# A change to a kernel

A Trainium2 kernel in raw Bass. Each change is traced through the code before it is run; then its result is given, and at the end why.

## The inputs

From the reference program:

~~~python
kernel_name = 'mk_cond_seq_d2_seqx_r4_4ecc62'
~~~

The reference program's inputs, by name, type and shape:

~~~text
x: float32 [16, 256, 256]
cond_1024: float32 [16, 256]
mask_BxS_bf1: bool [16, 256]
L0_cond_w_proj: float32 [512, 256]
L0_cond_b_proj: float32 [512]
L0_cond_rms_weight: float32 [256]
L1_cond_wq: float32 [256, 256]
L1_cond_bq: float32 [256]
L1_cond_wk: float32 [256, 256]
L1_cond_bk: float32 [256]
L1_cond_wv: float32 [256, 256]
L1_cond_bv: float32 [256]
L1_cond_wo: float32 [256, 256]
L1_cond_bo: float32 [256]
L1_cond_ln1_g: float32 [256]
L1_cond_ln1_b: float32 [256]
L1_cond_ada1_w: float32 [256, 512]
L1_cond_ada1_b: float32 [512]
L1_cond_ln2_g: float32 [256]
L1_cond_ln2_b: float32 [256]
L1_cond_ada2_w: float32 [256, 512]
L1_cond_ada2_b: float32 [512]
L1_cond_ff_w1: float32 [256, 1024]
L1_cond_ff_b1: float32 [1024]
L1_cond_ff_w2: float32 [1024, 256]
L1_cond_ff_b2: float32 [256]
~~~

## The kernel

This version passes the check below. Parts that the changes do not touch are left out, as marked.

~~~python
from contextlib import ExitStack
import numpy as np
import concourse.bass as bass
from concourse import mybir
F32 = mybir.dt.float32
F32R = mybir.dt.float32r
U8 = mybir.dt.uint8
ACT = mybir.ActivationFunctionType
ALU = mybir.AluOpType
AX = mybir.AxisListType
P = 128
NB, SEQ, D = 16, 256, 256
NH, HD = 16, 16
FF = 1024
NT = SEQ // P
KD = D // P
MF = FF // P
PAIRS = NH // 2
QUADS = NH // 4
STK = 64
VW = 32
EPS_RMS, EPS_LN, EPS_Q = 1e-6, 1e-5, 1e-5
ROUND = 1.5 * 2.0 ** 23
MASKED = 1e30
V_G, V_B, V_ADA, V_BV, V_F1, V_SPLIT, V_SEL = 0, 4, 8, 16, 18, 26, 27
V_ONE = V_SEL + NB
V_N = V_ONE + 1
R_QK, R_O, R_F, R_N = 0, 2 * D, 3 * D, 4 * D
SETUP_COND = 10
SETUP_WSUM = SETUP_COND + 1
SETUP_WQ = SETUP_WSUM + 2 * KD + 7
SETUP_EMB = SETUP_WQ + 4
SETUP_AFF = SETUP_EMB + 4
SETUP_ALL = SETUP_AFF + 6
PE_CT, PE_SUM, PE_EMB, PE_ADA, PE_BIAS = 1, 2, 3, 4, 5
def build(nc, x_in, cond, cond_t, mask, wproj_t, rows48, vecs, bias_row, rope, ident_in,
          wqkv_in, wo_in, ada1_in, ada2_in, w1_in, w2_in, out):
    with ExitStack() as ctx:
        def sb(name, shape, dt=F32):
            return ctx.enter_context(nc.sbuf_tensor(name, shape, dt))
        def pb(name, shape):
            return ctx.enter_context(nc.psum_tensor(name, shape, F32))
        def sem(name):
            return ctx.enter_context(nc.semaphore(name))
        X = sb("X", [P, NB * NT, D])
        wqkv = sb("wqkv", [P, 2, KD, 3 * D], F32R)
        wo = sb("wo", [P, 2, KD, D], F32R)
        w2 = sb("w2", [P, 2, MF, D], F32R)
        w1_raw = sb("w1_raw", [P, KD, FF])
        vec = sb("vec", [P, V_N])
        rope_sb = sb("rope_sb", [P, 2, NT, HD])
        ident = sb("ident", [P, P])
# ... lines 53 to 61 left out
        cqT = sb("cqT", [P, KD, 48])
        w_st = sb("w_st", [P, 4])
        r16 = sb("r16", [48, 3 * D])
        emb_r = sb("emb_r", [48, 2 * D], F32R)
        sel_b = sb("sel_b", [48, P], F32R)
        aff = sb("aff", [P, 2, 2 * KD, NB])
        aff_s = sb("aff_s", [P, 2, 2 * KD, NB])
        ss = sb("ss", [P, NT])
        ss2 = sb("ss2", [P, NT])
        rin = sb("rin", [P, NT])
        sq_junk = sb("sq_junk", [P, NT, D])
        bn = sb("bn", [P, NT, 6])
        mv = sb("mv", [P, NT, 2])
        var2 = sb("var2", [P, NT])
        rstd = sb("rstd", [P, NT])
        neg_half = sb("neg_half", [P, NT])
        eps_rms = sb("eps_rms", [P, NT])
        eps_ln = sb("eps_ln", [P, NT])
        wait_pad = sb("wait_pad", [P, 1])
        xh = sb("xh", [P, NT, D])
        hf = sb("hf", [P, KD, SEQ])
        hT = sb("hT", [P, 2, 2, KD, SEQ], F32R)
        rot = sb("rot", [P, NT, 2, 2 * D])
        qk = sb("qk", [P, NT, 2 * D])
        tok = sb("tok", [P, NT, 2, NH, STK], F32R)
        qst = sb("qst", [P, 2, PAIRS, SEQ], F32R)
        kst = sb("kst", [P, 2, PAIRS, SEQ], F32R)
        val = sb("val", [P, 2, NT, NH, VW])
        nmax = sb("nmax", [P, 2, NT, P])
        mrow = sb("mrow", [P, SEQ], F32R)
        prob = sb("prob", [P, 2, 4, NT, SEQ])
# ... lines 93 to 95 left out
        on = sb("on", [P, KD, SEQ])
# ... lines 97 to 99 left out
        mixed = nc.dram_tensor("mixed", (2, QUADS, P, SEQ), F32, kind="Internal").ap()
        rsums = nc.dram_tensor("rsums", (2, NH, SEQ), F32, kind="Internal").ap()
        prob_flat = prob[:].rearrange("p u h t n -> p (u h t n)")
        wp, wpq = (prob_flat[:, u * KD * 2 * D:(u + 1) * KD * 2 * D].rearrange("p (k n) -> p k n", k=KD) for u in range(2))
        ada_sb = [prob_flat[:, u * KD * 2 * D:(u + 1) * KD * 2 * D].rearrange("p (k n) -> p k n", k=KD) for u in (2, 3)]
        c16, cq16 = on[0:NB, 0, :], on[0:NB, 1, :]
        bv_cols = onf[:].rearrange("p k n -> p (k n)")[:, 0:KD * P].rearrange("p (k n) -> p k n", k=KD)
        emb, emb_h = xh[0:48].rearrange("p t n -> p (t n)"), onT[0:48, 0].rearrange("p k n -> p (k n)")
# ... lines 108 to 110 left out
        wqkv_raw = rot_flat[:, 0:KD * 3 * D].rearrange("p (k n) -> p k n", k=KD)
        wo_raw = rot_flat[:, KD * 3 * D:KD * 4 * D].rearrange("p (k n) -> p k n", k=KD)
        w2_raw = oT[:].rearrange("p u g n -> p (u g n)").rearrange("p (m n) -> p m n", m=MF)
        w1 = tok[:].rearrange("p t a h s -> p (t a h s)").rearrange("p (a k n) -> p a k n", a=2, k=KD)
        g_f = [src.rearrange("p (u m n) -> p u m n", u=2, m=2)[:, u] for src in (
            qk[:].rearrange("p t n -> p (t n)"), rot_flat[:, 2 * NT * D:4 * NT * D]) for u in range(2)]
        g_h, g_l = qst, kst
        yout = rot_flat[:, 0:2 * NT * D].rearrange("p (u t n) -> p u t n", u=2, t=NT)
        s1 = pb("s1", [P, 2, NT, SEQ])
        s2 = pb("s2", [P, 2, NT, SEQ])
        po = pb("po", [P, 2 * SEQ])
        mb = [pb(f"mb{i}", [P, 512]) for i in range(3)]
        ld = {k: sem("ld_" + k) for k in ("wp", "c16", "ident", "ada", "small", "wqkv", "w2", "w1")}
        x_loaded = [sem("x_loaded0"), sem("x_loaded1")]
        zeroed = sem("zeroed")
        dve_setup = sem("dve_setup")
        act_setup = sem("act_setup")
        pool_setup = sem("pool_setup")
        bias_ready, bo_added, b2_added = sem("bias_ready"), sem("bo_added"), sem("b2_added")
        pe_setup = sem("pe_setup")
        squared, rin_s, rin_ready, scaled, x1_ready = (sem(n) for n in ("squared", "rin_s", "rin_ready", "scaled", "x1_ready"))
        bn_s, mv_ready, rstd_s, rstd_ready, xh_ready = (sem(n) for n in ("bn_s", "mv_ready", "rstd_s", "rstd_ready", "xh_ready"))
        sel_ready, ab_done = sem("sel_ready"), sem("ab_done")
        xt_done, h_f, h_hi, hT_ready = (sem(n) for n in ("xt_done", "h_f", "h_hi", "hT_ready"))
        qk_done, rotated, summed, hi_ready, tok_ready = (sem(n) for n in ("qk_done", "rotated", "summed", "hi_ready", "tok_ready"))
        tq_done = [sem("tq_done0"), sem("tq_done1")]
        stk_ready = [sem("stk_ready0"), sem("stk_ready1")]
# ... lines 138 to 150 left out
        def ff_bank(m):
            return (s1, s2)[m // 4][:, m // 2 % 2, m % 2, :]
        def wait(eng, s, value):
            if not isinstance(value, int) or value > 0:
                eng.wait_ge(s, value)
        def pipeline(eng, iteration):
            for b in range(-3, 2):
                iteration(b, b % 2, b // 2)
            with eng.Fori(0, (NB - 5) // 2) as i:
                for u in range(2):
                    iteration(i * 2 + (2 + u), u, i + 1)
            for b in range(2 + (NB - 5) // 2 * 2, NB):
                iteration(b, b % 2, b // 2)
        def live(b):
            return not isinstance(b, int) or 0 <= b < NB
        def first(b):
            return isinstance(b, int) and b == -3
        def last(b):
            return isinstance(b, int) and b == NB - 1
        def feed_forward(eng, iteration):
            for n in range(1, 4):
                iteration(n, n % 2, n // 2)
            with eng.Fori(0, (NB - 5) // 2) as i:
                for u in range(2):
                    iteration(i * 2 + (4 + u), u, i + 2)
            for n in range(4 + (NB - 5) // 2 * 2, NB + 1):
                iteration(n, n % 2, n // 2)
        block = ctx.enter_context(nc.Block())
        def by(s, per, n):
            return lambda batch: (s, batch * per + n)
        USES = [(0, 1, by(stk_ready[1], 4, 1)), (1, 1, by(stk_ready[1], 4, 2)),
# ... lines 182 to 192 left out
        def bank(k):
            return mb[USES[k][0]]
        def bank_free(eng, b, k):
            m = USES[k][0]
            while True:
                b, k = (b, k - 1) if k else (b - 1, len(USES) - 1)
                if isinstance(b, int) and b < -3:
                    return
                if USES[k][0] == m and live(b + USES[k][1]):
                    break
            s, value = USES[k][2](b + USES[k][1])
            wait(eng, s, value)
        @block.sync
        def _(sp):
            sp.dma_start(c16, cond).then_inc(ld["c16"], 16)
            sp.dma_start(wp, wproj_t.rearrange("(k p) n -> p k n", p=P)).then_inc(ld["wp"], 16)
            sp.dma_start(ident[:], ident_in).then_inc(ld["ident"], 16)
            sp.dma_start(condT[:], cond_t.rearrange("(k p) n -> p k n", p=P)).then_inc(ld["ada"], 16)
            for n, a in enumerate((ada1_in, ada2_in)):
                sp.dma_start(ada_sb[n], a.rearrange("(k p) n -> p k n", p=P)).then_inc(ld["ada"], 16)
            sp.dma_start(r16[:], rows48).then_inc(ld["small"], 16)
            sp.dma_start(vec[:], vecs).then_inc(ld["small"], 16)
            sp.dma_start(rope_sb[:], rope).then_inc(ld["small"], 16)
            sp.dma_start(mask_u8[:], mask).then_inc(ld["small"], 16)
            sp.wait_ge(zeroed, 1)
            sp.dma_start(brow[0:1, :], bias_row).then_inc(ld["small"], 16)
            sp.dma_start(brow[32:33, :], bias_row).then_inc(ld["small"], 16)
            def load_x(b, par):
                sp.dma_start(X[:, bass.ds(b * NT, NT), :],
                             x_in[bass.ds(b * SEQ, SEQ), :].rearrange("(t p) n -> p t n", p=P)).then_inc(x_loaded[par], 16)
            load_x(0, 0)
            sp.dma_start(wqkv_raw, wqkv_in.rearrange("(k p) n -> p k n", p=P)).then_inc(ld["wqkv"], 16)
            load_x(1, 1)
            sp.dma_start(wo_raw, wo_in.rearrange("(k p) n -> p k n", p=P)).then_inc(ld["wqkv"], 16)
            sp.dma_start(w2_raw, w2_in.rearrange("(m p) n -> p m n", p=P)).then_inc(ld["w2"], 16)
            for b in (2, 3):
                sp.wait_ge(x_loaded[b % 2], 16)
                load_x(b, b % 2)
            sp.dma_start(w1_raw[:], w1_in.rearrange("(k p) n -> p k n", p=P)).then_inc(ld["w1"], 16)
            def maxima_to_stacks(par, u):
                for j in range(2):
                    sp.dma_start(qst[STK * j:STK * j + 1, par, 4 * u:4 * u + 4, :].bitcast(F32),
                                 mrow[32 * u + 4 * j:32 * u + 4 * j + 4, :].bitcast(F32)).then_inc(max_in[u], 16)
            def put_mixed(n, par, c):
                if live(n):
                    wait(sp, ot_ready, 4 * n + 2 * c + 2)
                    sp.dma_start(mixed[par, 2 * c:2 * c + 2].rearrange("g p n -> p g n"),
                                 oT[:, par, 2 * c:2 * c + 2, :]).then_inc(mix_put[c], 16)
                    for g in (2 * c, 2 * c + 1):
                        sp.dma_start(sums[32 * g:32 * g + 32, :], oT[HD:P:VW, par, g, :]).then_inc(sums_in, 16)
            def get_mixed(n, par, c):
                if live(n):
                    wait(sp, mix_put[c], 16 * (n + 1))
                    wait(sp, on_f, n)
                    rows = mixed[par, 2 * c:2 * c + 2].rearrange("g (j r) n -> (g j) r n", r=VW)
                    sp.dma_start(on[:, c, :], rows[:, 0:HD, :]).then_inc(mix_in[c], 16)
            def put_rsum(n, par):
                if live(n):
                    wait(sp, rsum_ready, n + 1)
                    sp.dma_start(rsums[par].rearrange("h (k n) -> (h k) n", k=8), rsum[:]).then_inc(rsum_put, 16)
            def get_rsum(n, par):
                if live(n):
                    wait(sp, rsum_put, 16 * (n + 1))
                    for c in range(KD):
                        rows = rsums[par, 8 * c:8 * c + 8].rearrange("h (o n) -> h o n", o=1)
                        sp.dma_start(rbc[:, c, :], rows.to_broadcast([8, HD, SEQ])).then_inc(rsum_in, 16)
            def iteration(b, par, hb):
                put_mixed(b - 1, 1 - par, 1)
# ... lines 261 to 279 left out
            def store(n, par, hn):
                if live(n - 1):
                    wait(sp, y_ready, n)
                    sp.dma_start(out[bass.ds((n - 1) * SEQ, SEQ), :].rearrange("(t p) n -> p t n", p=P),
                                 yout[:, 1 - par]).then_inc(stored[1 - par], 16)
            feed_forward(sp, store)
            for s in stored:
                sp.wait_ge(s, 16 * NB // 2)
        @block.gpsimd
        def _(pool):
            g = nc.gpsimd
            g.memset(brow, 0.0).then_inc(zeroed, 1)
            g.memset(cqT[:], 0.0).then_inc(zeroed, 1)
            g.memset(all_ones[:], 1.0).then_inc(zeroed, 1)
            g.memset(neg_half[:], -0.5).then_inc(zeroed, 1)
            g.memset(eps_rms[:], EPS_RMS).then_inc(zeroed, 1)
            g.memset(eps_ln[:], EPS_LN).then_inc(zeroed, 1)
            g.memset(nmax[:], 0.0).then_inc(zeroed, 1)
            g.memset(tok[:].bitcast(F32), 0.0).then_inc(zeroed, 1)
            g.memset(val[:], 0.0).then_inc(zeroed, 1)
            pool.wait_ge(zeroed, 9)
            g.memset(tok[:, :, 0, :, 1:2].bitcast(F32), 1.0).then_inc(zeroed, 1)
            g.memset(tok[:, :, 1, :, 0:1].bitcast(F32), 1.0).then_inc(zeroed, 1)
            pool.wait_ge(zeroed, 11)
            def on_lower(n):
                if live(n):
                    wait(pool, on_hi, n + 1)
                    g.tensor_tensor(onT[:, 1], onf[:], onT[:, 0].bitcast(F32), ALU.subtract).then_inc(ont_ready, 1)
            def iteration(b, par, hb):
                f, s, l = b + 2, b + 1, b + 3
                def inverse_rms():
                    if live(l):
                        wait(pool, squared, l + 1)
                        g.tensor_tensor(ss2[:], ss[:], eps_rms[:], ALU.add).then_inc(rin_s, 1)
                        wait(pool, rin_s, l + 1)
                        wait(pool, scaled, l)
                        g.tensor_tensor(rin[:], ss2[:], neg_half[:, 0:NT], ALU.pow).then_inc(rin_ready, 1)
                if live(l):
                    wait(pool, ab_done, l)
                    g.tensor_copy(sel_b[:], vec[0:48, bass.ds(l + V_SEL, 1)].to_broadcast([48, P])).then_inc(sel_ready, 1)
                if first(b):
                    inverse_rms()
                if live(f):
                    wait(pool, h_hi, f + 1)
                    g.tensor_tensor(hT[:, par, 1], hf[:], hT[:, par, 0].bitcast(F32), ALU.subtract).then_inc(hT_ready, 1)
                def add_bo():
                    if live(f):
                        if isinstance(f, int) and f == 0:
                            pool.wait_ge(bias_ready, 1)
                        wait(pool, xh_ready, f + 1)
                        x1 = X[:, bass.ds(f * NT, NT), :]
                        g.tensor_tensor(x1, x1, bias_sb[:, 0:1, :].to_broadcast([P, NT, D]), ALU.add).then_inc(bo_added, 1)
                early = isinstance(b, int) and b < 0
                if not early:
                    add_bo()
                if not first(b):
                    inverse_rms()
                def add(t):
                    if live(f):
                        wait(pool, rotated, 2 * f + t + 1)
                        wait(pool, hi_ready, 2 * (f - 1) + t + 1)
                        g.tensor_tensor(qk[:, t, :], rot[:, t, 0, :], rot[:, t, 1, :], ALU.add).then_inc(summed, 1)
                if live(s):
                    wait(pool, pv_done, 4 * b)
                    for t in range(NT):
                        m = g.tensor_copy(val[:, 1 - par, t, :, HD:HD + 1],
                                          mask_f[:, bass.ds(s, 1), t:t + 1].to_broadcast([P, NH, 1]))
                    m.then_inc(vmask_ready, 1)
                add(0)
                add(1)
                if first(b):
                    for n, (w, raw) in enumerate(((wqkv[:], wqkv_raw), (wo[:], wo_raw), (w2[:], w2_raw))):
                        pool.wait_ge(act_setup, n + 1)
                        g.tensor_tensor(w[:, 1], raw, w[:, 0].bitcast(F32), ALU.subtract).then_inc(pool_setup, 1)
                def lower(t):
                    if live(f):
                        wait(pool, hi_ready, 2 * f + t + 1)
                        slots = tok[:, t].rearrange("p a h (s e) -> p a h s e", e=HD)
                        src = qk[:, t, :].rearrange("p (a h e) -> p a h e", a=2, e=HD)
                        g.tensor_tensor(slots[:, 0, :, 3, :], src[:, 0], slots[:, 0, :, 1, :].bitcast(F32), ALU.subtract)
                        g.tensor_tensor(slots[:, 1, :, 2, :], src[:, 1], slots[:, 1, :, 1, :].bitcast(F32), ALU.subtract)
                        g.tensor_copy(slots[:, 1, :, 0, 1:2],
                                      mask_b[:, bass.ds(f, 1), t:t + 1].to_broadcast([P, NH, 1])).then_inc(tok_ready, 1)
                lower(0)
                lower(1)
                if live(l):
                    wait(pool, mv_ready, l + 1)
                    g.tensor_tensor(var2[:], mv[:, :, 1], eps_ln[:], ALU.add).then_inc(rstd_s, 1)
                    wait(pool, rstd_s, l + 1)
                    wait(pool, xh_ready, l)
                    g.tensor_tensor(rstd[:], var2[:], neg_half[:], ALU.pow).then_inc(rstd_ready, 1)
                if early:
                    add_bo()
                if last(b):
                    rstd2(0)
                    pool.wait_ge(act_setup, 4)
                    g.tensor_tensor(w1[:, 1], w1_raw[:], w1[:, 0].bitcast(F32), ALU.subtract).then_inc(pool_setup, 1)
                    h2_lower(0, 0)
                on_lower(b - 1)
                if last(b):
                    rstd2(1)
            pool.wait_ge(ld["small"], 16 * 6)
            def rstd2(n):
                if live(n):
                    wait(pool, mv2_ready, n + 1)
                    g.tensor_tensor(var2[:], mv[:, :, 1], eps_ln[:], ALU.add).then_inc(rstd2_s, 1)
                    wait(pool, rstd2_s, n + 1)
                    wait(pool, xh2_ready, n)
                    g.tensor_tensor(rstd[:], var2[:], neg_half[:], ALU.pow).then_inc(rstd2_ready, 1)
            def h2_lower(n, par):
                if live(n):
                    wait(pool, h2_hi, n + 1)
                    g.tensor_tensor(hT[:, par, 1], hf[:], hT[:, par, 0].bitcast(F32), ALU.subtract).then_inc(h2T_ready, 1)
            def g_lower(n, par, i):
                if live(n):
                    wait(pool, g_hi, 4 * n + i + 1)
                    m = slice(2 * i, 2 * i + 2)
                    g.tensor_tensor(g_l[:, par, m, :], g_f[i], g_h[:, par, m, :].bitcast(F32), ALU.subtract).then_inc(g_ready, 1)
            def add_b2(n):
                if live(n):
                    wait(pool, xh2_ready, n + 1)
                    x2 = X[:, bass.ds(n * NT, NT), :]
                    g.tensor_tensor(x2, x2, bias_sb[:, 1:2, :].to_broadcast([P, NT, D]), ALU.add).then_inc(b2_added, 1)
            def ff_iteration(n, par, hn):
                rstd2(n + 1)
                g_lower(n, par, 0)
                g_lower(n, par, 1)
                h2_lower(n + 1, 1 - par)
                g_lower(n, par, 2)
                add_b2(n - 1)
                g_lower(n, par, 3)
# ... lines 411 to 419 left out
        def _(act):
            def exp(b, p):
                if live(b):
                    wait(act, s2_done, 8 * b + p + 1)
                    if p % 2 == 0:
                        wait(act, pv_done, 4 * b + p // 2 - 1)
                    nc.scalar.activation(prob[:, (p // 2) % 2, 2 * (p % 2):2 * (p % 2) + 2].rearrange("p j t n -> p (j t n)"),
                                         s2[:].rearrange("p j t n -> p (j t n)"), ACT.Exp,
                                         scale=1.0 / float(np.sqrt(HD))).then_inc(exped, 1)
            def mix_out(b, par, g):
                if live(b):
                    wait(act, pv_done, 4 * b + g + 1)
                    if g == 0:
                        for put in mix_put:
                            wait(act, put, 16 * (b - 1))
                        wait(act, sums_in, 16 * QUADS * (b - 1))
                    nc.scalar.copy(oT[:, par, g, :], po[:, 0:SEQ]).then_inc(ot_ready, 1)
            def stack(n, par, u, w):
                if live(n):
                    t, keys = w // 2, w % 2
                    src = bank((U_STK0, U_STK1)[u][w])[:].rearrange("p (i n) -> p i n", i=4)
                    wait(act, tq_done[u], 4 * n + w + 1)
                    wait(act, s2_done, 8 * (n - 2) + 4 * (u + 1))
                    nc.scalar.copy((qst, kst)[keys][:, par, 4 * u:4 * u + 4, t * P:(t + 1) * P], src).then_inc(stk_ready[u], 1)
            def hi(f, t):
                if live(f):
                    wait(act, summed, 2 * f + t + 1)
                    wait(act, tq_done[1], 4 * (f - 1) + 2 * t + 2)
                    slots = tok[:, t].rearrange("p a h (s e) -> p a h s e", e=HD)
                    src = qk[:, t, :].rearrange("p (a h o e) -> p a h o e", a=2, o=1, e=HD)
                    nc.scalar.copy(slots[:, 0, :, 1:3, :], src[:, 0].to_broadcast([P, NH, 2, HD]))
                    nc.scalar.copy(slots[:, 1, :, 1:4:2, :],
                                   src[:, 1].to_broadcast([P, NH, 2, HD])).then_inc(hi_ready, 1)
            def affine2(n, src):
                if live(n):
                    wait(act, xt2_done, n + 1)
                    wait(act, h2T_ready, n)
                    for k in range(KD):
                        a = nc.scalar.activation(hf[:, k, :], src[:, k * SEQ:(k + 1) * SEQ], ACT.Identity,
                                                 bias=aff[:, 1, KD + k, bass.ds(n, 1)], scale=aff[:, 0, KD + k, bass.ds(n, 1)])
                    a.then_inc(h2_f, 1)
            def gelu(n, i):
                if live(n):
                    wait(act, f1_done, 4 * n + i + 1)
                    wait(act, g_ready, 4 * (n - 1) + i + 1)
                    for u in range(2):
                        m = 2 * i + u
                        a = nc.scalar.activation(g_f[i][:, u, :], ff_bank(m), ACT.Gelu, bias=vec[:, V_F1 + m:V_F1 + m + 1])
                    a.then_inc(gelued, 1)
            def ff_iteration(n, par, hn):
                gelu(n, 0)
                gelu(n, 1)
                affine2(n + 1, mb[1])
                gelu(n, 2)
                gelu(n, 3)
            def iteration(b, par, hb):
                f, s, l = b + 2, b + 1, b + 3
                if isinstance(b, int) and b == 0:
                    act.wait_ge(pool_setup, 3)
                exp(b, 0)
                mix_out(b - 1, 1 - par, 3)
                stack(s, 1 - par, 1, 0)
                stack(s, 1 - par, 1, 1)
                exp(b, 1)
                stack(s, 1 - par, 1, 2)
                stack(s, 1 - par, 1, 3)
                if live(l):
                    wait(act, x_loaded[1 - par], (hb + 2 + par) * 16)
                    wait(act, rin_ready, l)
                    for t in range(NT):
                        q = nc.scalar.activation(sq_junk[:, t, :], X[:, bass.ds(l * NT + t, 1), :].rearrange("p o n -> p (o n)"),
                                                 ACT.Square, scale=1.0 / float(np.sqrt(D)), accum_out=ss[:, t:t + 1])
                    q.then_inc(squared, 1)
                if first(b):
                    act.wait_ge(ld["wqkv"], 32)
                    nc.scalar.copy(wqkv[:, 0], wqkv_raw).then_inc(act_setup, 1)
                    nc.scalar.copy(wo[:, 0], wo_raw).then_inc(act_setup, 1)
                    act.wait_ge(ld["w2"], 16)
                    nc.scalar.copy(w2[:, 0], w2_raw).then_inc(act_setup, 1)
                    act.wait_ge(dve_setup, SETUP_AFF)
                exp(b, 2)
                if last(b):
                    affine2(0, x2_bank0)
                exp(b, 3)
                mix_out(b, par, 0)
                hi(f, 0)
                exp(b, 4)
                hi(f, 1)
                exp(b, 5)
                mix_out(b, par, 1)
                stack(f, par, 0, 0)
                stack(f, par, 0, 1)
# ... lines 512 to 516 left out
                if last(b + 1):
                    act.wait_ge(ld["w1"], 16)
                    act.wait_ge(tq_done[1], 4 * NB)
                    nc.scalar.copy(w1[:, 0], w1_raw[:]).then_inc(act_setup, 1)
                if last(b):
                    act.wait_ge(summed, 2 * NB)
                    act.wait_ge(tok_ready, 2 * NB)
                if live(l):
                    wait(act, xt_done, l + 1)
                    wait(act, hT_ready, l)
                    for k in range(KD):
                        a = nc.scalar.activation(hf[:, k, :], bank(U_XT)[:, k * SEQ:(k + 1) * SEQ], ACT.Identity,
                                                 bias=aff[:, 1, k, bass.ds(l, 1)], scale=aff[:, 0, k, bass.ds(l, 1)])
                    a.then_inc(h_f, 1)
            pipeline(act, iteration)
            affine2(1, mb[1])
            mix_out(NB - 1, 1, 3)
            gelu(0, 0)
            gelu(0, 1)
            gelu(0, 2)
            gelu(0, 3)
            feed_forward(act, ff_iteration)
        @block.vector
        def _(dve):
            v = nc.vector
            count = [0]
            def step(ins):
                count[0] += 1
                ins.then_inc(dve_setup, 1)
                dve.wait_ge(dve_setup, count[0])
            dve.wait_ge(ld["c16"], 16)
            step(v.tensor_reduce(c_st[:, 0:1], c16, AX.X, ALU.max, apply_absolute_value=True))
            step(v.tensor_scalar(c_st[:, 0:1], c_st[:, 0:1], EPS_Q, None, ALU.max))
# ... lines 550 to 557 left out
            assert count[0] == SETUP_COND
            dve.wait_ge(ld["wp"], 16)
            step(v.tensor_reduce(w_st[:, 0:1], wp, AX.XY, ALU.add, apply_absolute_value=True))
            assert count[0] == SETUP_WSUM
            dve.wait_ge(pe_setup, PE_CT)
            dve.wait_ge(zeroed, 3)
            for k in range(KD):
                for o in (0, 32):
                    step(v.tensor_copy(cqT[:, k, o:o + NB], mb[0][:, k * NB:(k + 1) * NB]))
            dve.wait_ge(pe_setup, PE_SUM)
            step(v.tensor_scalar(w_st[:, 1:2], mb[1][:, 0:1], 1.0 / (2 * D * D), EPS_Q, ALU.mult, ALU.max))
            step(v.reciprocal(w_st[:, 2:3], w_st[:, 1:2]))
            step(v.tensor_scalar(wpq, wp, w_st[:, 2:3], ROUND, ALU.mult, ALU.add))
            step(v.tensor_scalar(wpq, wpq, ROUND, 1.0, ALU.subtract, ALU.min))
            step(v.tensor_scalar(wpq, wpq, -1.0, w_st[:, 1:2], ALU.max, ALU.mult))
            step(v.tensor_tensor(wpq, wpq, wp, ALU.subtract))
            step(v.tensor_tensor(wpq, wpq, wp, ALU.add))
            assert count[0] == SETUP_WQ
            dve.wait_ge(ld["small"], 16 * 6)
            dve.wait_ge(pe_setup, PE_EMB)
            step(v.tensor_tensor(emb, mb[2][0:48, :], r16[:, 0:2 * D], ALU.add))
            step(v.scalar_tensor_tensor(out=emb[:, 0:D], in0=emb[:, 0:D], scalar=1.0, in1=r16[:, 2 * D:3 * D],
                                        op0=ALU.add, op1=ALU.mult))
            step(v.tensor_copy(emb_h, emb))
            step(v.scalar_tensor_tensor(out=emb_r[:], in0=emb_h.bitcast(F32), scalar=vec[0:48, V_SPLIT:V_SPLIT + 1], in1=emb,
                                        op0=ALU.mult, op1=ALU.add))
            assert count[0] == SETUP_EMB
            dve.wait_ge(pe_setup, PE_ADA)
            def column(c, n):
                return vec[:, c:c + n].rearrange("p (m o) -> p m o", o=1).to_broadcast([P, n, NB])
            step(v.tensor_tensor(aff_s[:].rearrange("p s m b -> p (s m) b"), po[:, 0:8 * NB].rearrange("p (m b) -> p m b", b=NB),
                                 column(V_ADA, 8), ALU.add))
            step(v.scalar_tensor_tensor(out=aff[:, 0], in0=aff_s[:, 1], scalar=1.0, in1=column(V_G, 4), op0=ALU.add, op1=ALU.mult))
            step(v.scalar_tensor_tensor(out=aff[:, 1], in0=aff_s[:, 1], scalar=1.0, in1=column(V_B, 4), op0=ALU.add, op1=ALU.mult))
            step(v.tensor_tensor(aff[:, 1], aff[:, 1], aff_s[:, 0], ALU.add))
            assert count[0] == SETUP_AFF
            def setup_rest():
                step(v.tensor_copy(brow_h, brow))
                step(v.scalar_tensor_tensor(out=brow_r[:], in0=brow_h.bitcast(F32), scalar=vec[:, V_SPLIT:V_SPLIT + 1], in1=brow,
                                            op0=ALU.mult, op1=ALU.add))
                dve.wait_ge(zeroed, 11)
                step(v.tensor_copy(ones_r[:], vec[:, V_ONE:V_ONE + 1].to_broadcast([P, P])))
                step(v.tensor_copy(mask_f[:], mask_u8[:]))
                step(v.tensor_scalar(mask_b[:], mask_f[:], -1.0, MASKED, ALU.add, ALU.mult))
                step(v.tensor_copy(bv_cols, vec[:, V_BV:V_BV + KD].rearrange("p (k o) -> p k o", o=1).to_broadcast([P, KD, P])))
                assert count[0] == SETUP_ALL
                dve.wait_ge(pool_setup, 3)
            def maxima(s, p):
                if live(s):
                    u, i = p // 4, p % 4
                    wait(dve, s1_done, 8 * s + p + 1)
                    if i == 0:
                        wait(dve, mt_done, 2 * (s - 1) + u + 1)
                    dst = nmax[:, u].rearrange("p t (j i) -> p j t i", i=4)
                    v.tensor_reduce(dst[:, 8 * u:8 * u + 2, :, i:i + 1], s1[:], AX.X, ALU.max, negate=True).then_inc(maxed, 1)
            def maxima_row(n, u):
                if live(n):
                    wait(dve, mt_done, 2 * n + u + 1)
                    wait(dve, max_in[u], 32 * n)
                    v.tensor_copy(mrow[32 * u:32 * u + 8, :], bank((U_MT0, U_MT1)[u])[32 * u:32 * u + 8, 0:SEQ]).then_inc(mrow_ready, 1)
            def rotate(f, t):
                if live(f):
# ... lines 620 to 625 left out
                    v.tensor_tensor(rot[:, t, 1, :].rearrange("p (h i two) -> p h i two", i=HD // 2, two=2), swap,
                                    rope_sb[:, 1, t:t + 1, :].rearrange("p o (i two) -> p o i two", two=2)
                                    .to_broadcast([P, 2 * NH, HD // 2, 2]), ALU.mult).then_inc(rotated, 1)
            def invert(n):
                if live(n):
                    wait(dve, sums_in, 16 * QUADS * (n + 1))
                    wait(dve, rsum_put, 16 * n)
                    v.reciprocal(rsum[:], sums[:]).then_inc(rsum_ready, 1)
            def normalise(n):
                if live(n):
                    for c in range(KD):
                        wait(dve, mix_in[c], 16 * (n + 1))
                    wait(dve, rsum_in, 16 * KD * (n + 1))
                    wait(dve, ont_ready, n)
                    v.tensor_tensor(onf[:], on[:], rbc[:], ALU.mult).then_inc(on_f, 1)
            def on_upper(n):
                if live(n):
                    wait(dve, on_f, n + 1)
                    wait(dve, wo_done, n)
                    v.tensor_copy(onT[:, 0], onf[:]).then_inc(on_hi, 1)
            def residual(n):
                if live(n):
                    wait(dve, wo_done, n + 1)
                    wait(dve, bo_added, n + 1)
                    x2 = X[:, bass.ds(n * NT, NT), :]
                    v.tensor_tensor(x2, bank(U_WO)[:].rearrange("p (t n) -> p t n", t=NT), x2, ALU.add).then_inc(x2_ready, 1)
            def iteration(b, par, hb):
                f, s, l = b + 2, b + 1, b + 3
# ... lines 654 to 665 left out
                if live(l):
# ... lines 667 to 674 left out
                    x1 = X[:, bass.ds(l * NT, NT), :]
                    v.tensor_tensor(x1, x1, ab[:, 1].to_broadcast([P, NT, D]), ALU.add).then_inc(x1_ready, 1)
                if isinstance(f, int) and f == 0:
                    dve.wait_ge(pe_setup, PE_BIAS)
                    v.tensor_copy(bias_sb[:].rearrange("p a n -> p (a n)"),
                                  s1[:, 0].rearrange("p t n -> p (t n)")).then_inc(bias_ready, 1)
# ... lines 681 to 697 left out
                if live(l):
                    wait(dve, x1_ready, l + 1)
                    v.tensor_copy(wait_pad[:], ident[:, 0:1])
                    for t in range(NT):
                        a = v.bn_stats(bn[:, t, :], X[:, bass.ds(l * NT + t, 1), :].rearrange("p o n -> p (o n)"))
                    a.then_inc(bn_s, 1)
                    wait(dve, bn_s, l + 1)
                    v.tensor_copy(wait_pad[:], ident[:, 0:1])
                    for t in range(NT):
                        a = v.bn_aggr(mv[:, t, :], bn[:, t, :])
# ... lines 708 to 723 left out
            def h2_upper(n, par):
                if live(n):
                    wait(dve, h2_f, n + 1)
                    wait(dve, f1_done, 4 * (n - 1))
                    v.tensor_copy(hT[:, par, 0], hf[:]).then_inc(h2_hi, 1)
            def norm2(n):
                if live(n):
# ... lines 731 to 733 left out
                    wait(dve, bn2_s, n + 1)
                    v.tensor_copy(wait_pad[:], ident[:, 0:1])
                    for t in range(NT):
                        a = v.bn_aggr(mv[:, t, :], bn[:, t, :])
# ... lines 738 to 744 left out
            def g_upper(n, par, i):
                if live(n):
                    if i == 0:
                        wait(dve, f2_done, n - 1)
                    wait(dve, gelued, 4 * n + i + 1)
                    v.tensor_copy(g_h[:, par, 2 * i:2 * i + 2, :], g_f[i]).then_inc(g_hi, 1)
            def ff_iteration(n, par, hn):
# ... lines 752 to 759 left out
                if live(n - 1):
# ... lines 761 to 763 left out
                    v.tensor_tensor(yout[:, 1 - par], mb[2 * (1 - par)][:].rearrange("p (t n) -> p t n", t=NT),
                                    X[:, bass.ds((n - 1) * NT, NT), :], ALU.add).then_inc(y_ready, 1)
            pipeline(dve, iteration)
            h2_upper(1, 1)
# ... lines 768 to 779 left out
        def _(pe):
            def mm(o, lhs, rhs, start=True, stop=True):
                return nc.tensor.matmul(o, lhs, rhs, start=start, stop=stop, skip_group_check=True)
            def mm3(o, lhs, rhs, start=True, stop=True):
                mm(o, lhs[0], rhs[0], start, False)
                mm(o, lhs[0], rhs[1], False, False)
                return mm(o, lhs[1], rhs[0], False, stop)
            pe.wait_ge(ld["ident"], 16)
            pe.wait_ge(dve_setup, SETUP_COND)
            for k in range(KD):
                a = nc.tensor.transpose(mb[0][:, k * NB:(k + 1) * NB], cq16[:, k * P:(k + 1) * P], ident[0:NB, 0:NB])
            a.then_inc(pe_setup, 1)
            pe.wait_ge(zeroed, 3)
            pe.wait_ge(dve_setup, SETUP_WSUM)
            mm(mb[1][:, 0:1], all_ones[:], w_st[:, 0:1]).then_inc(pe_setup, 1)
            pe.wait_ge(ld["ada"], 48)
            for n in range(2):
                if n == 1:
                    pe.wait_ge(dve_setup, SETUP_WQ)
                    for k in range(KD):
                        a = mm(mb[2][0:48, :], cqT[:, k, :], wpq[:, k, :], k == 0, k == KD - 1)
                    a.then_inc(pe_setup, 1)
                for m in range(4):
                    c = (m // KD * 2 + n) * KD + m % KD
                    for k in range(KD):
                        a = mm(po[:, c * NB:(c + 1) * NB], ada_sb[n][:, k, m * P:(m + 1) * P],
                               condT[:, k, :], k == 0, k == KD - 1)
            a.then_inc(pe_setup, 1)
            pe.wait_ge(dve_setup, SETUP_EMB)
            def scores(b, par, p):
                if live(b):
                    if p % 4 == 0:
                        wait(pe, max_in[p // 4], 32 * (b + 1))
                    wait(pe, exped, 8 * b + p)
                    for t in range(NT):
                        for j in range(2):
                            r = slice(STK * j, STK * (j + 1))
                            a = mm(s2[:, j, t, :], kst[r, par, p, t * P:(t + 1) * P], qst[r, par, p, :])
                    a.then_inc(s2_done, 1)
            def scores_for_max(s, par, p):
                if live(s):
# ... lines 821 to 842 left out
            def stack(b, n, u, w):
                if live(n):
                    t, keys, k = w // 2, w % 2, (U_STK0, U_STK1)[u][w]
                    if u == 0 and keys == 0:
                        wait(pe, tok_ready, 2 * n + t + 1)
                    bank_free(pe, b, k)
                    src = tok[:, t, keys].rearrange("p (i j) s -> p i (j s)", j=2).bitcast(F32)
                    for i in range(4):
                        a = nc.tensor.transpose(bank(k)[:, i * P:(i + 1) * P], src[:, 4 * u + i, :], ident[:])
                    a.then_inc(tq_done[u], 1)
            def maxima_t(b, n, u):
                if live(n):
                    k = (U_MT0, U_MT1)[u]
                    wait(pe, maxed, 8 * n + 4 * (u + 1))
                    bank_free(pe, b, k)
                    for t in range(NT):
                        a = nc.tensor.transpose(bank(k)[:, t * P:(t + 1) * P], nmax[:, u, t, :], ident[:])
                    a.then_inc(mt_done, 1)
            def project_qk(b, f, par, t):
                if live(f):
                    if isinstance(f, int) and f == 0 and t == 0:
                        pe.wait_ge(dve_setup, SETUP_ALL)
                        rows = s1[:, 0].rearrange("p t n -> p (t n)")
                        mm(rows, ones_r[:], brow_r[:, R_O:R_N], True, False)
                        for k in range(KD):
                            a = mm(rows[:, 0:D], bv_cols[:, k, :], wo_raw[:, k, :], False, k == KD - 1)
                        a.then_inc(pe_setup, 1)
                        pe.wait_ge(pool_setup, 2)
                    if t == 0:
                        wait(pe, hT_ready, f + 1)
                    bank_free(pe, b, U_QK[t])
                    for k in range(KD):
                        mm3(bank(U_QK[t])[:], [hT[:, par, a, k, t * P:(t + 1) * P] for a in (0, 1)],
                            [wqkv[:, a, k, 0:2 * D] for a in (0, 1)], k == 0, False)
                    mm(bank(U_QK[t])[:], ones_r[:], brow_r[:, R_QK:R_QK + 2 * D], False, True).then_inc(qk_done, 1)
            def project_v(b, s, par):
                if live(s):
                    bank_free(pe, b, U_V)
                    for t in range(NT):
                        for k in range(KD):
                            a = mm3(bank(U_V)[:, t * D:(t + 1) * D], [hT[:, par, a, k, t * P:(t + 1) * P] for a in (0, 1)],
                                    [wqkv[:, a, k, 2 * D:3 * D] for a in (0, 1)], k == 0, k == KD - 1)
                    a.then_inc(v_done, 1)
            def project_out(b, n):
                if live(n):
                    wait(pe, ont_ready, n + 1)
                    bank_free(pe, b, U_WO)
                    for t in range(NT):
                        o = bank(U_WO)[:, t * D:(t + 1) * D]
                        for k in range(KD):
                            a = mm3(o, [onT[:, a, k, t * P:(t + 1) * P] for a in (0, 1)], [wo[:, a, k, :] for a in (0, 1)],
                                    k == 0, k == KD - 1)
                    a.then_inc(wo_done, 1)
            def rows_ab(b, l):
                if live(l):
                    wait(pe, sel_ready, l + 1)
                    bank_free(pe, b, U_AB)
                    mm(bank(U_AB)[:], sel_b[:], emb_r[:]).then_inc(ab_done, 1)
            def x_t(b, l):
                if live(l):
                    wait(pe, xh_ready, l + 1)
                    bank_free(pe, b, U_XT)
                    for k in range(KD):
                        for t in range(NT):
                            a = nc.tensor.transpose(bank(U_XT)[:, k * SEQ + t * P:k * SEQ + (t + 1) * P],
                                                    xh[:, t, k * P:(k + 1) * P], ident[:])
                    a.then_inc(xt_done, 1)
            def iteration(b, par, hb):
                f, s, l, odd = b + 2, b + 1, b + 3, 1 - par
                def attend(p):
                    scores(b, par, p)
                    scores_for_max(s, odd, p)
                    if p == 0:
                        mix(b - 1, odd, 3)
                    elif p % 2 == 0:
                        mix(b, par, p // 2 - 1)
                    if last(b) and p >= 5 and p < 7:
                        pe.wait_ge(pool_setup, 4)
                        ff1(0, 0, p - 5)
# ... lines 922 to 949 left out
            def x2_t(n, dst):
                if live(n):
                    wait(pe, xh2_ready, n + 1)
                    wait(pe, h2_f, n)
                    for k in range(KD):
                        for t in range(NT):
                            a = nc.tensor.transpose(dst[:, k * SEQ + t * P:k * SEQ + (t + 1) * P],
                                                    xh[:, t, k * P:(k + 1) * P], ident[:])
                    a.then_inc(xt2_done, 1)
            def ff1(n, par, i):
                if live(n):
                    if i == 0:
                        wait(pe, h2T_ready, n + 1)
                    wait(pe, gelued, 4 * (n - 1) + i + 1)
                    for m in (2 * i, 2 * i + 1):
                        for k in range(KD):
                            a = mm3(ff_bank(m), [w1[:, a, k, m * P:(m + 1) * P] for a in (0, 1)],
                                    [hT[:, par, a, k, :] for a in (0, 1)], k == 0, k == KD - 1)
                    a.then_inc(f1_done, 1)
# ... lines 969 to 996 left out
def kernel(**inputs):
# ... lines 998 to 1000 left out
    def columns(v):
        return v.reshape(-1, P).T
# ... lines 1003 to 1039 left out
    for name, v in ins.items():
        arrays[f"in_{name}"] = v = np.ascontiguousarray(v)
        args.append(nc.dram_tensor(f"in_{name}", v.shape, mybir.dt.from_np(v.dtype), kind="ExternalInput").ap())
    args.append(nc.dram_tensor("out_0", (NB * SEQ, D), F32, kind="ExternalOutput").ap())
# ... lines 1044 to 1047 left out
~~~

## The check

Each version is built for the chip and then run in the instruction-level simulator with its race detector on. The run must end, and the outputs must be finite and agree with the reference within bounds. A version can fail by a data race, a semaphore race, a deadlock, NaN or inf, wrong values, a read of memory that it has not written, or a refusal by the build. The simulator fills memory that was never written with NaN and refuses most reads of bytes that still belong to an earlier tile.

## Change 1, to the kernel above

~~~diff
--- before.py
+++ after.py
@@ -28,11 +28,11 @@
 R_QK, R_O, R_F, R_N = 0, 2 * D, 3 * D, 4 * D
 SETUP_COND = 10
 SETUP_WSUM = SETUP_COND + 1
-SETUP_WQ = SETUP_WSUM + 2 * KD + 7
-SETUP_EMB = SETUP_WQ + 4
-SETUP_AFF = SETUP_EMB + 4
-SETUP_ALL = SETUP_AFF + 6
-PE_CT, PE_SUM, PE_EMB, PE_ADA, PE_BIAS = 1, 2, 3, 4, 5
+SETUP_WQ = SETUP_WSUM + 2 * KD + 2 + 5 * KD
+SETUP_AFF = SETUP_WQ + 4
+SETUP_EMB = SETUP_AFF + 2
+SETUP_ALL = SETUP_EMB + 1 + 6
+PE_CT, PE_SUM, PE_ADA, PE_EMB, PE_BIAS = 1, 2, 3, 4, 5
 def build(nc, x_in, cond, cond_t, mask, wproj_t, rows48, vecs, bias_row, rope, ident_in,
           wqkv_in, wo_in, ada1_in, ada2_in, w1_in, w2_in, out):
     with ExitStack() as ctx:
@@ -77,6 +77,7 @@
         neg_half = sb("neg_half", [P, NT])
         eps_rms = sb("eps_rms", [P, NT])
         eps_ln = sb("eps_ln", [P, NT])
+        zero_col = sb("zero_col", [P, 1])
         wait_pad = sb("wait_pad", [P, 1])
         xh = sb("xh", [P, NT, D])
         hf = sb("hf", [P, KD, SEQ])
@@ -122,7 +123,8 @@
         mb = [pb(f"mb{i}", [P, 512]) for i in range(3)]
         ld = {k: sem("ld_" + k) for k in ("wp", "c16", "ident", "ada", "small", "wqkv", "w2", "w1")}
         x_loaded = [sem("x_loaded0"), sem("x_loaded1")]
-        zeroed = sem("zeroed")
+        zeroed, cleared = sem("zeroed"), sem("cleared")
+        emb_hi, w2_split = sem("emb_hi"), sem("w2_split")
         dve_setup = sem("dve_setup")
         act_setup = sem("act_setup")
         pool_setup = sem("pool_setup")
@@ -294,13 +296,12 @@
             g.memset(neg_half[:], -0.5).then_inc(zeroed, 1)
             g.memset(eps_rms[:], EPS_RMS).then_inc(zeroed, 1)
             g.memset(eps_ln[:], EPS_LN).then_inc(zeroed, 1)
+            g.memset(zero_col[:], 0.0).then_inc(zeroed, 1)
             g.memset(nmax[:], 0.0).then_inc(zeroed, 1)
-            g.memset(tok[:].bitcast(F32), 0.0).then_inc(zeroed, 1)
-            g.memset(val[:], 0.0).then_inc(zeroed, 1)
-            pool.wait_ge(zeroed, 9)
+            pool.wait_ge(cleared, 2)
             g.memset(tok[:, :, 0, :, 1:2].bitcast(F32), 1.0).then_inc(zeroed, 1)
             g.memset(tok[:, :, 1, :, 0:1].bitcast(F32), 1.0).then_inc(zeroed, 1)
-            pool.wait_ge(zeroed, 11)
+            pool.wait_ge(zeroed, 10)
             def on_lower(n):
                 if live(n):
                     wait(pool, on_hi, n + 1)
@@ -348,7 +349,7 @@
                 add(0)
                 add(1)
                 if first(b):
-                    for n, (w, raw) in enumerate(((wqkv[:], wqkv_raw), (wo[:], wo_raw), (w2[:], w2_raw))):
+                    for n, (w, raw) in enumerate(((wqkv[:], wqkv_raw), (wo[:], wo_raw))):
                         pool.wait_ge(act_setup, n + 1)
                         g.tensor_tensor(w[:, 1], raw, w[:, 0].bitcast(F32), ALU.subtract).then_inc(pool_setup, 1)
                 def lower(t):
@@ -370,6 +371,9 @@
                     g.tensor_tensor(rstd[:], var2[:], neg_half[:], ALU.pow).then_inc(rstd_ready, 1)
                 if early:
                     add_bo()
+                if isinstance(b, int) and b == -1:
+                    pool.wait_ge(act_setup, 3)
+                    g.tensor_tensor(w2[:, 1], w2_raw, w2[:, 0].bitcast(F32), ALU.subtract).then_inc(pool_setup, 1)
                 if last(b):
                     rstd2(0)
                     pool.wait_ge(act_setup, 4)
@@ -491,12 +495,16 @@
                                                  ACT.Square, scale=1.0 / float(np.sqrt(D)), accum_out=ss[:, t:t + 1])
                     q.then_inc(squared, 1)
                 if first(b):
+                    act.wait_ge(ld["wqkv"], 16)
+                    nc.scalar.copy(wqkv[:, 0], wqkv_raw).then_inc(act_setup, 1)
+                    act.wait_ge(dve_setup, SETUP_EMB)
+                    nc.scalar.copy(emb_h, emb).then_inc(emb_hi, 1)
                     act.wait_ge(ld["wqkv"], 32)
-                    nc.scalar.copy(wqkv[:, 0], wqkv_raw).then_inc(act_setup, 1)
                     nc.scalar.copy(wo[:, 0], wo_raw).then_inc(act_setup, 1)
+                    act.wait_ge(dve_setup, SETUP_AFF)
+                if isinstance(b, int) and b == -2:
                     act.wait_ge(ld["w2"], 16)
                     nc.scalar.copy(w2[:, 0], w2_raw).then_inc(act_setup, 1)
-                    act.wait_ge(dve_setup, SETUP_AFF)
                 exp(b, 2)
                 if last(b):
                     affine2(0, x2_bank0)
@@ -528,6 +536,9 @@
                         a = nc.scalar.activation(hf[:, k, :], bank(U_XT)[:, k * SEQ:(k + 1) * SEQ], ACT.Identity,
                                                  bias=aff[:, 1, k, bass.ds(l, 1)], scale=aff[:, 0, k, bass.ds(l, 1)])
                     a.then_inc(h_f, 1)
+            act.wait_ge(zeroed, 7)
+            nc.scalar.copy(tok[:].rearrange("p t a h s -> p (t a h s)"), zero_col[:].to_broadcast([P, NT * 2 * NH * STK])).then_inc(cleared, 1)
+            nc.scalar.copy(val[:].rearrange("p u t h s -> p (u t h s)"), zero_col[:].to_broadcast([P, 2 * NT * NH * VW])).then_inc(cleared, 1)
             pipeline(act, iteration)
             affine2(1, mb[1])
             mix_out(NB - 1, 1, 3)
@@ -567,21 +578,14 @@
             dve.wait_ge(pe_setup, PE_SUM)
             step(v.tensor_scalar(w_st[:, 1:2], mb[1][:, 0:1], 1.0 / (2 * D * D), EPS_Q, ALU.mult, ALU.max))
             step(v.reciprocal(w_st[:, 2:3], w_st[:, 1:2]))
-            step(v.tensor_scalar(wpq, wp, w_st[:, 2:3], ROUND, ALU.mult, ALU.add))
-            step(v.tensor_scalar(wpq, wpq, ROUND, 1.0, ALU.subtract, ALU.min))
-            step(v.tensor_scalar(wpq, wpq, -1.0, w_st[:, 1:2], ALU.max, ALU.mult))
-            step(v.tensor_tensor(wpq, wpq, wp, ALU.subtract))
-            step(v.tensor_tensor(wpq, wpq, wp, ALU.add))
+            for k in range(KD):
+                step(v.tensor_scalar(wpq[:, k], wp[:, k], w_st[:, 2:3], ROUND, ALU.mult, ALU.add))
+                step(v.tensor_scalar(wpq[:, k], wpq[:, k], ROUND, 1.0, ALU.subtract, ALU.min))
+                step(v.tensor_scalar(wpq[:, k], wpq[:, k], -1.0, w_st[:, 1:2], ALU.max, ALU.mult))
+                step(v.tensor_tensor(wpq[:, k], wpq[:, k], wp[:, k], ALU.subtract))
+                step(v.tensor_tensor(wpq[:, k], wpq[:, k], wp[:, k], ALU.add))
             assert count[0] == SETUP_WQ
             dve.wait_ge(ld["small"], 16 * 6)
-            dve.wait_ge(pe_setup, PE_EMB)
-            step(v.tensor_tensor(emb, mb[2][0:48, :], r16[:, 0:2 * D], ALU.add))
-            step(v.scalar_tensor_tensor(out=emb[:, 0:D], in0=emb[:, 0:D], scalar=1.0, in1=r16[:, 2 * D:3 * D],
-                                        op0=ALU.add, op1=ALU.mult))
-            step(v.tensor_copy(emb_h, emb))
-            step(v.scalar_tensor_tensor(out=emb_r[:], in0=emb_h.bitcast(F32), scalar=vec[0:48, V_SPLIT:V_SPLIT + 1], in1=emb,
-                                        op0=ALU.mult, op1=ALU.add))
-            assert count[0] == SETUP_EMB
             dve.wait_ge(pe_setup, PE_ADA)
             def column(c, n):
                 return vec[:, c:c + n].rearrange("p (m o) -> p m o", o=1).to_broadcast([P, n, NB])
@@ -591,17 +595,25 @@
             step(v.scalar_tensor_tensor(out=aff[:, 1], in0=aff_s[:, 1], scalar=1.0, in1=column(V_B, 4), op0=ALU.add, op1=ALU.mult))
             step(v.tensor_tensor(aff[:, 1], aff[:, 1], aff_s[:, 0], ALU.add))
             assert count[0] == SETUP_AFF
+            dve.wait_ge(pe_setup, PE_EMB)
+            step(v.tensor_tensor(emb, mb[2][0:48, :], r16[:, 0:2 * D], ALU.add))
+            step(v.scalar_tensor_tensor(out=emb[:, 0:D], in0=emb[:, 0:D], scalar=1.0, in1=r16[:, 2 * D:3 * D],
+                                        op0=ALU.add, op1=ALU.mult))
+            assert count[0] == SETUP_EMB
+            dve.wait_ge(emb_hi, 1)
+            step(v.scalar_tensor_tensor(out=emb_r[:], in0=emb_h.bitcast(F32), scalar=vec[0:48, V_SPLIT:V_SPLIT + 1], in1=emb,
+                                        op0=ALU.mult, op1=ALU.add))
             def setup_rest():
                 step(v.tensor_copy(brow_h, brow))
                 step(v.scalar_tensor_tensor(out=brow_r[:], in0=brow_h.bitcast(F32), scalar=vec[:, V_SPLIT:V_SPLIT + 1], in1=brow,
                                             op0=ALU.mult, op1=ALU.add))
-                dve.wait_ge(zeroed, 11)
+                dve.wait_ge(zeroed, 10)
                 step(v.tensor_copy(ones_r[:], vec[:, V_ONE:V_ONE + 1].to_broadcast([P, P])))
                 step(v.tensor_copy(mask_f[:], mask_u8[:]))
                 step(v.tensor_scalar(mask_b[:], mask_f[:], -1.0, MASKED, ALU.add, ALU.mult))
                 step(v.tensor_copy(bv_cols, vec[:, V_BV:V_BV + KD].rearrange("p (k o) -> p k o", o=1).to_broadcast([P, KD, P])))
                 assert count[0] == SETUP_ALL
-                dve.wait_ge(pool_setup, 3)
+                dve.wait_ge(pool_setup, 2)
             def maxima(s, p):
                 if live(s):
                     u, i = p // 4, p % 4
@@ -794,18 +806,17 @@
             mm(mb[1][:, 0:1], all_ones[:], w_st[:, 0:1]).then_inc(pe_setup, 1)
             pe.wait_ge(ld["ada"], 48)
             for n in range(2):
-                if n == 1:
-                    pe.wait_ge(dve_setup, SETUP_WQ)
-                    for k in range(KD):
-                        a = mm(mb[2][0:48, :], cqT[:, k, :], wpq[:, k, :], k == 0, k == KD - 1)
-                    a.then_inc(pe_setup, 1)
                 for m in range(4):
                     c = (m // KD * 2 + n) * KD + m % KD
                     for k in range(KD):
                         a = mm(po[:, c * NB:(c + 1) * NB], ada_sb[n][:, k, m * P:(m + 1) * P],
                                condT[:, k, :], k == 0, k == KD - 1)
             a.then_inc(pe_setup, 1)
-            pe.wait_ge(dve_setup, SETUP_EMB)
+            for k in range(KD):
+                pe.wait_ge(dve_setup, SETUP_WQ - 5 * (KD - 1 - k))
+                a = mm(mb[2][0:48, :], cqT[:, k, :], wpq[:, k, :], k == 0, k == KD - 1)
+            a.then_inc(pe_setup, 1)
+            pe.wait_ge(dve_setup, SETUP_EMB + 1)
             def scores(b, par, p):
                 if live(b):
                     if p % 4 == 0:
~~~

### Trace

1. The diff, hunk by hunk.
   - Constants: SETUP_WQ, SETUP_AFF, SETUP_EMB and SETUP_ALL are recomputed, and PE_ADA and PE_EMB swap.
   - New SBUF `zero_col` [P, 1]; new semaphores `cleared`, `emb_hi` and `w2_split`.
   - Pool: the memsets of `tok` and `val` go, a `zero_col` memset comes, `pool.wait_ge(cleared, 2)` is new and the last `zeroed` target becomes 10.
   - Pool: the `w2` subtract moves from b = -3 to the end of b = -1.
   - ACT at b = -3: a wait on `ld["wqkv"]` at 16, the `wqkv` copy, a new copy `emb_h` <- `emb`, a wait at 32, then the `wo` copy. The `w2` copy moves to b = -2.
   - ACT before the pipeline: zero copies into `tok` and `val`.
   - DVE: quantisation per k; `emb` after `aff`; `emb_h` comes from ACT; waits on `zeroed` 10 and `pool_setup` 2.
   - PE: the `ada` matmuls come first, then the two embedding matmuls into `mb[2]`, each with its own wait; the final wait is SETUP_EMB + 1.

2. Setup counts. SETUP_WSUM = 11. The cqT copies give 15, two `w_st` steps 17, the k = 0 quantisation 22, k = 1 gives 27; SETUP_WQ = 11 + 4 + 2 + 10 = 27. The four `aff` steps reach 31 and the two `emb` steps 33. `emb_r` makes 34, and six steps in `setup_rest` make 40 = 33 + 1 + 6. Both asserts and SETUP_ALL agree.

3. PE waits. For k = 0 the target is 27 - 5 = 22, the moment `wpq[:, 0]` is finished; for k = 1 it is 27. `pe_setup` increments run transpose 1, sum 2, ada 3, emb 4, bias 5, matching the new PE constants. DVE reads `po` after 3 while PE writes `mb[2]`, a different bank. PE then waits for 34, beyond the reads of `po` (28) and `mb[2]` (32), so later uses of those banks are ordered.

4. Clearing. Pool issues brow 1, cqT 2, all_ones 3, neg_half 4, eps_rms 5, eps_ln 6, zero_col 7, nmax 8. ACT waits for 7, so `zero_col` is written before its read. The shapes hold: NT*2*NH*STK = 4096 and 2*NT*NH*VW = 2048. ACT may read and write SBUF. The ones memsets follow `cleared` 2 and bring `zeroed` to 10, which Pool and DVE await. ACT's clear needs only Pool's unblocked memsets, so no cycle arises.

5. Does the `emb_h` copy meet a stale or overwritten `emb`? ACT waits for `dve_setup` 33, and DVE waits for `emb_hi` 1 before reading `emb_h`. DVE's later writes to `xh` follow the completed `emb_r` step. The round trip is closed, and DVE needs no Pool subtract before 34, so ACT's wait for 33 can be met.

6. Does the moved `w2` split survive? `w2_raw` lies in `oT`. ACT copies it at b = -2 (`act_setup` 3), Pool subtracts at b = -1 (`pool_setup` 3), and ACT at b = 0 does `act.wait_ge(pool_setup, 3)` before its first `mix_out`. Pool's end of b = -1 follows `rstd` for l = 2, on which ACT's own end of b = -1 already depends through `xt_done` 3; the added `add_bo` needs only `xh_ready` 2. No cycle appears in the printed lines. `rot` holds only `wqkv_raw` and `wo_raw`, so `pool_setup` 2 is sufficient for DVE.

7. The new first wait on the weights: `act.wait_ge(ld["wqkv"], 16)`. SP issues, in order, `sp.dma_start(wqkv_raw, ...).then_inc(ld["wqkv"], 16)`, `load_x(1, 1)`, and `sp.dma_start(wo_raw, ...).then_inc(ld["wqkv"], 16)`. Does anything hold the `wo` DMA until the `wqkv` DMA has landed? Between the two there is no wait of SP; only the x load, which increments `x_loaded[1]`.

8. The value 16 therefore has two sources. The Trainium skill's page on DMA bandwidth and descriptors states that a DMA's 16 comes as single increments from up to 16 engines that finish independently, and that with two DMAs in flight on one semaphore a wait can pass before the first has landed, because the second's early completions fill the count. For instance, 15 engines done with `wqkv` and one of those done with `wo` also give 16, with one engine's share of `wqkv_raw` missing.

9. Can queue order close this? The same page says completion is not FIFO per issuing engine, and that each engine's semaphore write is ordered only after that engine's own earlier writes. One engine may run ahead through both DMAs. Queue order leaves the gap open.

10. Does another wait before the copy close it? ACT's preceding waits in b = -3 are `zeroed` 7, `x_loaded[0]` at 16 ((hb + 2 + par) with par = 1, hb = -2 gives 1) and `rin_ready` at 0, which is skipped. `x_loaded[0]` concerns `load_x(0, 0)`, issued before `wqkv`. None concerns `wqkv_raw`. The wait at 32 stands after the copy; before the change it stood in front and required both DMAs in full.

11. Other shared load semaphores are awaited at full totals: `ld["ada"]` at 48 and `ld["small"]` at 96. For `x_loaded`, SP waits for 16 before the next load of that parity. The wait at 16 on `ld["wqkv"]` is the one partial wait seen.

12. Weighing. Counts, clearing, the embedding round trip and the `w2` move close on printed lines; hidden lines for DVE's iteration remain unseen. The open fault is a wait that increments of two DMAs can meet, present in program structure on every schedule. The unordered read of `wqkv_raw` follows from it, and wrong values would be only possible. The forecast is that the race detector reports the semaphore `ld["wqkv"]` at ACT's wait for 16.

Verdict before the run: it fails with a semaphore race (chance of passing: 7 in 100).

### Result

The version failed with a semaphore race.

~~~text
SemaphoreRace: Activation (I-1002) waits for semaphore $105 ld_wqkv >= 16, which can be met by SP (I-66) (incremented it to 16) and also by SP (I-68) (incremented it to 32): on hardware the wait may pass after either.
~~~

## Trying a fix

Step 8 found it: `$105 ld_wqkv >= 16`, ACT's wait I-1002, can be met by increments of SP's I-66 or I-68, the `wqkv_raw` and `wo_raw` loads. Each load needs its own count; a separate semaphore supplies it without making SP hold back the second load.

~~~diff
--- before.py
+++ after.py
@@ -122,5 +122,5 @@
         po = pb("po", [P, 2 * SEQ])
         mb = [pb(f"mb{i}", [P, 512]) for i in range(3)]
-        ld = {k: sem("ld_" + k) for k in ("wp", "c16", "ident", "ada", "small", "wqkv", "w2", "w1")}
+        ld = {k: sem("ld_" + k) for k in ("wp", "c16", "ident", "ada", "small", "wqkv", "wo", "w2", "w1")}
         x_loaded = [sem("x_loaded0"), sem("x_loaded1")]
         zeroed, cleared = sem("zeroed"), sem("cleared")
@@ -226,5 +226,5 @@
             sp.dma_start(wqkv_raw, wqkv_in.rearrange("(k p) n -> p k n", p=P)).then_inc(ld["wqkv"], 16)
             load_x(1, 1)
-            sp.dma_start(wo_raw, wo_in.rearrange("(k p) n -> p k n", p=P)).then_inc(ld["wqkv"], 16)
+            sp.dma_start(wo_raw, wo_in.rearrange("(k p) n -> p k n", p=P)).then_inc(ld["wo"], 16)
             sp.dma_start(w2_raw, w2_in.rearrange("(m p) n -> p m n", p=P)).then_inc(ld["w2"], 16)
             for b in (2, 3):
@@ -500,5 +500,5 @@
                     act.wait_ge(dve_setup, SETUP_EMB)
                     nc.scalar.copy(emb_h, emb).then_inc(emb_hi, 1)
-                    act.wait_ge(ld["wqkv"], 32)
+                    act.wait_ge(ld["wo"], 16)
                     nc.scalar.copy(wo[:, 0], wo_raw).then_inc(act_setup, 1)
                     act.wait_ge(dve_setup, SETUP_AFF)
~~~

After the patch `ld["wqkv"]` and `ld["wo"]` each receive 16 from one DMA, so ACT's two waits need their whole loads. Both stay before the copies that read them. The new semaphore adds one to the total, and a left-out wait for `ld["wqkv"]` at 32 would deadlock, though none is printed. A fault behind the first, in the clearing or the moved `w2` split, is the larger risk; the printed orders there close, so passing is likely. Chance of passing: 84 in 100.

The patched version passed the check.

The pass confirms that one count per load ends the ambiguity for the simulator; the patched version was not run on a chip. The patch cures the fault and gives up no part of the change; it costs one more semaphore. A wait of SP for `ld["wqkv"]` at 16 before the `wo_raw` load would also order the increments, but would hold back that load. The left-out wait that the forecast feared did not show.

## Why change 1 failed

When the increments come from DMAs, as here, a wait for a count is safe from an increment that it did not count only if that increment is ordered after the wait or after the increments counted. Here the increments of the `wo_raw` load (I-68) are ordered after neither ACT's wait nor the increments of the `wqkv_raw` load (I-66), so the message names both loads; the Trainium skill's page on DMA bandwidth and descriptors gives the ground. Before the change, a wait for both totals stood before both copies.

A chip could be harmed: by the skill page the copy may read part of `wqkv_raw` before it lands (not run).

The trace in hindsight. Steps 7 and 8 decided it, with 15 + 1 = 16 as the case. Steps 9 and 10 rightly close the ways out.

Step 10 has one misplacement: "ACT's preceding waits in b = -3 are `zeroed` 7". That wait stands before `pipeline(act, iteration)`; the finding is unaffected. Step 6 speaks of "the added `add_bo`", but the change does not add that call: `if early:` with `add_bo()` stands in the kernel before it too. The counts 27, 31, 33, 34 and 40 for DVE, 10 for `zeroed`, and 16 for `x_loaded[0]` recompute.

Step 6 found no cycle only in the printed lines, since part of the iterations is left out. The patched version keeps the clearing, the `emb_h` round trip and the moved `w2` split, and its pass settles those doubts for the simulator.

To carry over. When a change splits one wait on a semaphore shared by several DMAs into an earlier partial wait, check whether the later DMA's increments are ordered after that wait or after the earlier DMA's increments; where they are ordered after neither, a count that equals the first DMA's share does not show that the first DMA has landed.
